# Splitting the edge-score projections into separate PSUM bank pairs, and the gate phase that reuses that space

A Trainium2 kernel in raw Bass, reviewed for correctness before it was run.

## The reference

~~~python
import numpy as np
import jax
import jax.numpy as jnp
def _softmax(x, axis=-1):
    return jax.nn.softmax(x, axis=axis)
def _gelu(x):
    return jax.nn.gelu(x, approximate=True)
def _silu(x):
    return jax.nn.silu(x)
def _sigmoid(x):
    return jax.nn.sigmoid(x)
def _layernorm(x, axis=-1, eps=1e-05):
    m = jnp.mean(x, axis=axis, keepdims=True)
    v = jnp.var(x, axis=axis, keepdims=True)
    return (x - m) / jnp.sqrt(v + eps)
def _scatter_add(tgt, idx, src, axis=0):
    return tgt.at[idx].add(src)
def _segment_sum(src, seg, n):
    return jax.ops.segment_sum(src, seg, n)
kernel_name = 'mk_gnn_resnorm_d1_gnn_r8_5285e3'
def setup_inputs(seed: int=0):
    np.random.seed(seed)
    _w = jnp.asarray
    def _rec_inputs():
        import jax
        import jax.numpy as jnp
        _gk = jax.random.key(seed)
        x = -0.000202 + 1 * jax.random.normal(jax.random.fold_in(_gk, 1), (6250, 128), jnp.float32)
        src = jax.random.randint(jax.random.fold_in(_gk, 2), (200000,), 0, 6250, jnp.int32)
        dst = jnp.minimum((6250 * jax.random.uniform(jax.random.fold_in(_gk, 3), (200000,)) ** 2.0).astype(jnp.int32), 49999)
        _o = jnp.argsort(dst, stable=True)
        src = src[_o]
        dst = dst[_o]
        return (x, src, dst)
    x, src, dst = _rec_inputs()
    def _L0_gnn_setup():
        import jax, jax.numpy as jnp
        import numpy as np
        LN_EPS = 1e-05
        N_NODES = 6250
        IN_DIM = 128
        OUT_DIM = 128
        N_EDGES = 100000
        def _ln(x, g, b):
            m = jnp.mean(x, axis=-1, keepdims=True)
            v = jnp.mean((x - m) ** 2, axis=-1, keepdims=True)
            return (x - m) * jax.lax.rsqrt(v + LN_EPS) * g + b
        key = jax.random.key(seed)
        ks = jax.random.split(key, 16)
        def lin(k, fan_in, fan_out):
            return jax.random.normal(k, (fan_in, fan_out), dtype=jnp.float32) / np.sqrt(fan_in)
        x = jax.random.normal(ks[0], (N_NODES, IN_DIM), dtype=jnp.float32)
        edge_index = jax.random.randint(ks[1], (2, N_EDGES), 0, N_NODES, dtype=jnp.int64)
        return {'x': x, 'edge_index': edge_index, 'W1': lin(ks[2], IN_DIM, OUT_DIM), 'b1': jnp.zeros((OUT_DIM,), jnp.float32), 'g1': jnp.ones((OUT_DIM,), jnp.float32), 'bt1': jnp.zeros((OUT_DIM,), jnp.float32), 'We1': lin(ks[3], 2 * OUT_DIM, OUT_DIM), 'be1': jnp.zeros((OUT_DIM,), jnp.float32), 'We2': lin(ks[4], OUT_DIM, 1), 'be2': jnp.zeros((1,), jnp.float32), 'Wn1': lin(ks[5], OUT_DIM, OUT_DIM), 'bn1': jnp.zeros((OUT_DIM,), jnp.float32), 'Wn2': lin(ks[6], OUT_DIM, 1), 'bn2': jnp.zeros((1,), jnp.float32), 'Wg': lin(ks[7], 2 * OUT_DIM, OUT_DIM), 'bg': jnp.zeros((OUT_DIM,), jnp.float32), 'g2': jnp.ones((OUT_DIM,), jnp.float32), 'bt2': jnp.zeros((OUT_DIM,), jnp.float32)}
    _L0_gnn_all = _L0_gnn_setup()
    _L0_gnn_in = {k: v for k, v in _L0_gnn_all.items() if k in ('W1', 'b1', 'g1', 'bt1', 'We1', 'be1', 'We2', 'be2', 'Wn1', 'bn1', 'Wn2', 'bn2', 'Wg', 'bg', 'g2', 'bt2')}
    del _L0_gnn_all
    return {'x': x, 'src': src, 'dst': dst, 'L0_gnn_W1': _L0_gnn_in['W1'], 'L0_gnn_b1': _L0_gnn_in['b1'], 'L0_gnn_g1': _L0_gnn_in['g1'], 'L0_gnn_bt1': _L0_gnn_in['bt1'], 'L0_gnn_We1': _L0_gnn_in['We1'], 'L0_gnn_be1': _L0_gnn_in['be1'], 'L0_gnn_We2': _L0_gnn_in['We2'], 'L0_gnn_be2': _L0_gnn_in['be2'], 'L0_gnn_Wn1': _L0_gnn_in['Wn1'], 'L0_gnn_bn1': _L0_gnn_in['bn1'], 'L0_gnn_Wn2': _L0_gnn_in['Wn2'], 'L0_gnn_bn2': _L0_gnn_in['bn2'], 'L0_gnn_Wg': _L0_gnn_in['Wg'], 'L0_gnn_bg': _L0_gnn_in['bg'], 'L0_gnn_g2': _L0_gnn_in['g2'], 'L0_gnn_bt2': _L0_gnn_in['bt2']}
def reference(x, src, dst, L0_gnn_W1, L0_gnn_b1, L0_gnn_g1, L0_gnn_bt1, L0_gnn_We1, L0_gnn_be1, L0_gnn_We2, L0_gnn_be2, L0_gnn_Wn1, L0_gnn_bn1, L0_gnn_Wn2, L0_gnn_bn2, L0_gnn_Wg, L0_gnn_bg, L0_gnn_g2, L0_gnn_bt2):
    import jax
    import jax.numpy as jnp
    def _L0_gnn_ref(x, edge_index, W1, b1, g1, bt1, We1, be1, We2, be2, Wn1, bn1, Wn2, bn2, Wg, bg, g2, bt2):
        import jax, jax.numpy as jnp
        import numpy as np
        LN_EPS = 1e-05
        N_NODES = 6250
        IN_DIM = 128
        OUT_DIM = 128
        N_EDGES = 100000
        def _ln(x, g, b):
            m = jnp.mean(x, axis=-1, keepdims=True)
            v = jnp.mean((x - m) ** 2, axis=-1, keepdims=True)
            return (x - m) * jax.lax.rsqrt(v + LN_EPS) * g + b
        n = x.shape[0]
        h = jax.nn.relu(_ln(x @ W1 + b1, g1, bt1))
        row, col = (edge_index[0], edge_index[1])
        h_src = h[row]
        ef = jnp.concatenate([h_src, h[col]], axis=1)
        edge_weights = jax.nn.sigmoid(jax.nn.relu(ef @ We1 + be1) @ We2 + be2)[:, 0]
        node_weights = jax.nn.sigmoid(jax.nn.relu(h @ Wn1 + bn1) @ Wn2 + bn2)[:, 0]
        _ = node_weights
        aggr = jax.ops.segment_sum(edge_weights[:, None] * h_src, col, num_segments=n)
        gate = jax.nn.sigmoid(jnp.concatenate([h, aggr], axis=-1) @ Wg + bg)
        h_new = gate * aggr + (1.0 - gate) * h
        return _ln(h_new, g2, bt2)
    edge_index = jnp.stack([src, dst])
    x = _layernorm(x + _L0_gnn_ref(x, edge_index, L0_gnn_W1, L0_gnn_b1, L0_gnn_g1, L0_gnn_bt1, L0_gnn_We1, L0_gnn_be1, L0_gnn_We2, L0_gnn_be2, L0_gnn_Wn1, L0_gnn_bn1, L0_gnn_Wn2, L0_gnn_bn2, L0_gnn_Wg, L0_gnn_bg, L0_gnn_g2, L0_gnn_bt2), axis=-1)
    return x
_drawn_inputs = setup_inputs
def setup_inputs(seed=0):
    import zlib
    import numpy as np
    out = dict(_drawn_inputs(seed))
    spreads = {'L0_gnn_b1': (0.0, 0.1),
     'L0_gnn_g1': (1.0, 0.2),
     'L0_gnn_bt1': (0.0, 0.1),
     'L0_gnn_be1': (0.0, 0.672),
     'L0_gnn_bn1': (0.0, 0.1),
     'L0_gnn_bg': (0.0, 0.321),
     'L0_gnn_g2': (1.0, 0.2),
     'L0_gnn_bt2': (0.0, 0.1)}
    factors = {}
    for name, (base, spread) in spreads.items():
        noise = np.random.default_rng([zlib.crc32(name.encode()), seed]).standard_normal(out[name].shape)
        drawn = base * np.exp(spread * noise) if base else spread * noise
        out[name] = jnp.asarray(drawn.astype(out[name].dtype))
    for name, factor in factors.items():
        out[name] = (out[name] * factor).astype(out[name].dtype)
    return out
~~~

## The kernel before

This version failed with a data race:

~~~text
PsumBankConflict: PSUM bank conflict (core 0): DVE READ(psum) and the earlier Activation READ(psum) both use PSUM bank 4, partitions 0-31, and nothing orders them: the earlier instruction is Activation instruction #38 and engine DVE is only synchronized with Activation instructions through #37. Two engines may not access one 2048-byte PSUM bank within the same 32-partition quadrant at the same time, reads included and whether or not their bytes overlap (here partitions 0-127 on Activation and 0-127 on DVE): the bank is one single-ported RAM per partition and the hardware does not arbitrate. On trn2 the NEFF runs to completion and NRT reports TRAINIUM_NC_ERROR_TYPE_PSUM_COLLISION (NRT_EXEC_COMPLETED_WITH_ERR, code 1004), a colliding read can return corrupted data and a colliding Activation or DVE write is mostly dropped; measured for every pairing of a PE write, an Activation read or write and a DVE read or write in one block, clean across quadrants and across banks. Order the two with a semaphore wait, or put them on different banks. (neuron-cc's scheduler fences such pairs, in a pass concourse does not run; Tile serializes the accesses to each PSUM bank.)
Prior Instruction I-600 : ACT Activation out=[dt.float32@region_set:R[Activation_tmp_598][[8192, 128], [1, 896]]] in=[dt.float32@psum_set+2048:[[4096, 128], [256, 7], [1, 128]], 0, 1, 0] func=ActivationFunctionType.Copy  update:S[a_set]++1
[cut]
~~~

~~~python
import concourse.bass as bass
from concourse import mybir
from contextlib import ExitStack
def gnn_layer(nc, x, src, dst, W1, b1, g1, bt1, We1, be1, We2, be2, Wg, bg, g2, bt2, out):
    f32, bf16, i32, u32 = mybir.dt.float32, mybir.dt.bfloat16, mybir.dt.int32, mybir.dt.uint32
    ALU, ACT, AX = mybir.AluOpType, mybir.ActivationFunctionType, mybir.AxisListType.X
    ds = bass.ds
    P = 128
    EPS = 1e-5
    N, D = x.shape
    E = src.shape[0]
    BLOCKS = -(-N // P)
    LAST = N - (BLOCKS - 1) * P
    STEP = 7
    STEPS = BLOCKS // STEP
    assert D == P and STEPS * STEP == BLOCKS and 96 < LAST < P
    BIG = P * BLOCKS - 1
    W = STEP * D
    TILES = 4
    SLOTS = 8
    HALF = SLOTS // 2
    AHEAD = 4
    GE = TILES * P
    GROUPS = -(-E // (GE * SLOTS)) * SLOTS
    ROUNDS = GROUPS // SLOTS
    RW = 2048
    RT, RG = RW // P, RW // GE
    ROWS = GROUPS * GE // RW
    FULL = E // RW
    REST = E - FULL * RW
    assert ROWS * RW == GROUPS * GE and 96 < ROWS <= P and FULL == ROWS - 1 and REST
    STAGED = HALF * TILES
    EDGE_TILES = GROUPS * TILES
    ctx = ExitStack()
    with ctx:
        def sb(name, shape, dt=f32):
            return ctx.enter_context(nc.sbuf_tensor(name, shape, dt))
        def sem(name):
            return ctx.enter_context(nc.semaphore(name))
        table = nc.dram_tensor("node_table", [BLOCKS * P, 2 * D], f32)
        x_all = sb("x_all", [P, BLOCKS, D])
        h_all = sb("h_all", [P, BLOCKS, D])
        aggr = sb("aggr", [P, BLOCKS, D])
        b_parts = sb("b_parts", [P, BLOCKS, 3, D], bf16)
        src_idx = sb("src_idx", [P, EDGE_TILES + SLOTS * TILES], i32)
        dst_col = sb("dst_col", [P, EDGE_TILES])
        region = sb("region", [P, SLOTS * TILES * 2 * D])
        src_rows = region[0:ROWS, 0:RW].bitcast(i32)
        dst_rows = region[0:ROWS, RW:2 * RW].bitcast(i32)
        src_rows_f = region[0:ROWS, 2 * RW:3 * RW]
        dst_rows_f = region[0:ROWS, 3 * RW:4 * RW]
        a_all = region[:, 0:BLOCKS * D].rearrange("p (b f) -> p b f", f=D)
        ring = region[:, :].rearrange("p (t f) -> p t f", f=2 * D)
        idx_stage = sb("idx_stage", [P, 2, STAGED], i32)
        onehot = sb("onehot", [P, 4 * GE], bf16)
        onehotT = sb("onehotT", [P, 2 * GE], bf16)
        weighted = sb("weighted", [P, GE])
        score = sb("score", [P, 2 * TILES])
        weight = sb("weight", [P, 2 * TILES])
        relu_dot = sb("relu_dot", [P, D])
        tmp = sb("tmp", [P, 2, W])
        gate = sb("gate", [P, W])
        stats = sb("stats", [P, STEP, 6])
        mv = sb("mv", [P, BLOCKS, 2])
        mv_step = sb("mv_step", [P, STEP, 2])
        sd = sb("sd", [P, BLOCKS])
        rstd = sb("rstd", [P, BLOCKS])
        ident = sb("ident", [P, P])
        ident_bf = sb("ident_bf", [P, P], bf16)
        iota_sb = sb("iota_sb", [P, P])
        neg_base = sb("neg_base", [P, BLOCKS])
        eps = sb("eps", [P, 1])
        w1_sb = sb("w1_sb", [P, D])
        we1_sb = sb("we1_sb", [P, 2 * D])
        wg_sb = sb("wg_sb", [P, 2, D])
        b1_bc, g1_bc, bt1_bc, be1_bc, we2_bc, bg_bc, g2_bc, bt2_bc = (
            sb(n, [P, D]) for n in ("b1_bc", "g1_bc", "bt1_bc", "be1_bc", "we2_bc", "bg_bc", "g2_bc", "bt2_bc"))
        be2_bc = sb("be2_bc", [P, 1])
        bounds = sb("bounds", [P, RG, 2], i32)
        extremes = sb("extremes", [P, RG, 2])
        group_bounds = sb("group_bounds", [1, GROUPS * 2], i32)
        spans = sb("spans", [1, GROUPS])
        zeros = sb("zeros", [1, GROUPS])
        visit_ends_f = sb("visit_ends_f", [1, GROUPS])
        visit_ends = sb("visit_ends", [1, AHEAD + GROUPS], i32)
        psum = ctx.enter_context(nc.psum_tensor("psum", [P, 4096], f32))
        ps_x = psum[:, 0:W]
        ps_h = psum[:, 1024:1024 + W]
        ps_ab = psum[:, 2048:2048 + 2 * W]
        BANK = 512
        ps_onehotT = psum[:, 0:2 * BANK].bitcast(bf16)
        ps_z = psum[:, 2 * BANK:4 * BANK]
        ps_sum = psum[:, 4 * BANK:6 * BANK]
        iota = psum[:, 6 * BANK:6 * BANK + P]
        x_in = [sem(f"x_in{i}") for i in range(STEPS)]
        x_ready = sem("x_ready")
        src_loaded = sem("src_loaded")
        dst_loaded = sem("dst_loaded")
        params_in = sem("params_in")
        pads_set = sem("pads_set")
        consts_zeroed = sem("consts_zeroed")
        consts_set = sem("consts_set")
        ident_bf_set = sem("ident_bf_set")
        src_cast = sem("src_cast")
        dst_cast = sem("dst_cast")
        cols_T = sem("cols_T")
        cols_out = sem("cols_out")
        extremes_set = sem("extremes_set")
        bounds_cast = sem("bounds_cast")
        bounds_set = sem("bounds_set")
        bounds_moved = sem("bounds_moved")
        ends_set = sem("ends_set")
        xT_psum = sem("xT_psum")
        xT_set = sem("xT_set")
        pre_psum = sem("pre_psum")
        pre_set = sem("pre_set")
        stats_set = sem("stats_set")
        mv_set = sem("mv_set")
        aggregated = sem("aggregated")
        dve_turn = sem("dve_turn")
        sd_set = sem("sd_set")
        rstd_set = sem("rstd_set")
        centred = sem("centred")
        normed = sem("normed")
        h_set = sem("h_set")
        hT_psum = sem("hT_psum")
        hT_set = sem("hT_set")
        ab_psum = sem("ab_psum")
        a_set = sem("a_set")
        b_set = sem("b_set")
        table_stored = sem("table_stored")
        hi_set = sem("hi_set")
        rest1_set = sem("rest1_set")
        mid_set = sem("mid_set")
        lo_set = sem("lo_set")
        edge_ready = sem("edge_ready")
        edges_done = sem("edges_done")
        xb_set = sem("xb_set")
        idx_staged = [sem(f"idx_staged{i}") for i in range(2)]
        gathered = [sem(f"gathered{i}") for i in range(SLOTS)]
        groups_ready = sem("groups_ready")
        slots_free = sem("slots_free")
        pool_turn = sem("pool_turn")
        onehot_set = sem("onehot_set")
        onehotT_psum = sem("onehotT_psum")
        onehotT_set = sem("onehotT_set")
        z_psum = sem("z_psum")
        score_set = sem("score_set")
        weight_set = sem("weight_set")
        weighted_set = sem("weighted_set")
        sum_psum = sem("sum_psum")
        aggr_set = sem("aggr_set")
        hgT_psum = sem("hgT_psum")
        hgT_set = sem("hgT_set")
        gate_psum = sem("gate_psum")
        gate_in = sem("gate_in")
        gate_set = sem("gate_set")
        diff_set = sem("diff_set")
        gated = sem("gated")
        mixed = sem("mixed")
        mv2_set = sem("mv2_set")
        sd2_set = sem("sd2_set")
        rstd2_set = sem("rstd2_set")
        centred2 = sem("centred2")
        y_set = sem("y_set")
        mv3_set = sem("mv3_set")
        sd3_set = sem("sd3_set")
        rstd3_set = sem("rstd3_set")
        out_set = sem("out_set")
        stored = sem("stored")
        LEAD = 3
        FIRST = 2
        PARAMS = 12
        def steps(t, i):
            return t[:, ds(i * STEP, STEP)]
        def step_bc(v):
            return v[:, :].unsqueeze(1).to_broadcast([P, STEP, D])
        def grid(t):
            return t.rearrange("p (b f) -> p b f", f=D)
        def group_blocks(eng, g):
            first = eng.value_load(group_bounds[0:1, ds(g * 2, 1)], min_val=0, max_val=BLOCKS - 1)
            past = eng.value_load(group_bounds[0:1, ds(g * 2 + 1, 1)], min_val=1, max_val=BLOCKS)
            return first, past
        block = ctx.enter_context(nc.Block())
        @block.sync
        def _(sp):
            x_blocks = x[0:(BLOCKS - 1) * P, :].rearrange("(b p) f -> p b f", p=P)
            for i in range(STEPS):
                n = STEP if i < STEPS - 1 else STEP - 1
                sp.dma_start(x_all[:, i * STEP:i * STEP + n, :],
                             x_blocks[:, i * STEP:i * STEP + n, :]).then_inc(x_in[i], 16)
            sp.wait_ge(pads_set, 3)
            sp.dma_start(x_all[0:LAST, BLOCKS - 1, :], x[(BLOCKS - 1) * P:N, :]).then_inc(x_in[STEPS - 1], 16)
            for i in range(STEPS):
                sp.wait_ge(x_in[i], 16 if i < STEPS - 1 else 32)
                sp.sem_inc(x_ready, 1)
            sp.wait_ge(bounds_set, 1)
            sp.dma_start(group_bounds[0:1, :], bounds[0:ROWS, :, :].rearrange("p g b -> p (g b)")).then_inc(bounds_moved, 16)
            tab = table[:, :].rearrange("(b p) f -> p b f", p=P)
            with sp.Fori(0, STEPS) as i:
                sp.wait_ge(h_set, i + 1)
                sp.dma_start(steps(tab, i)[:, :, D:2 * D], steps(h_all, i)).then_inc(table_stored, 16)
                sp.wait_ge(a_set, i + 1)
                sp.dma_start(steps(tab, i)[:, :, 0:D], steps(a_all, i)).then_inc(table_stored, 16)
            sp.wait_ge(cols_out, 8)
            sp.wait_ge(ends_set, 1)
            for half in range(2):
                sp.dma_start(idx_stage[:, half, :], src_idx[:, half * STAGED:(half + 1) * STAGED]).then_inc(idx_staged[half], 16)
            sp.sem_inc(slots_free, AHEAD)
            with sp.Fori(0, ROUNDS) as r:
                for k in range(SLOTS):
                    sp.wait_ge(gathered[k], (r + 1) * (16 * TILES))
                    sp.sem_inc(groups_ready, 1)
                    if k % HALF == HALF - 1:
                        half = k // HALF
                        sp.dma_start(idx_stage[:, half, :],
                                     src_idx[:, ds((r + 1) * (SLOTS * TILES) + half * STAGED, STAGED)]).then_inc(idx_staged[half], 16)
                    end = sp.value_load(visit_ends[0:1, ds(r * SLOTS + k, 1)], min_val=1, max_val=GROUPS * BLOCKS + LEAD)
                    sp.wait_ge(sum_psum, end)
                    sp.sem_inc(slots_free, 1)
            for half in range(2):
                sp.wait_ge(idx_staged[half], 16 * (ROUNDS + 1))
            out_blocks = out[0:(BLOCKS - 1) * P, :].rearrange("(b p) f -> p b f", p=P)
            with sp.Fori(0, STEPS - 1) as i:
                sp.wait_ge(out_set, i + 1)
                sp.dma_start(steps(out_blocks, i), steps(aggr, i)).then_inc(stored, 16)
            sp.wait_ge(out_set, STEPS)
            sp.dma_start(out_blocks[:, (STEPS - 1) * STEP:BLOCKS - 1, :], aggr[:, (STEPS - 1) * STEP:BLOCKS - 1, :]).then_inc(stored, 16)
            sp.dma_start(out[(BLOCKS - 1) * P:N, :], aggr[0:LAST, BLOCKS - 1, :]).then_inc(stored, 16)
            sp.wait_ge(stored, 16 * (STEPS + 1))
        @block.gpsimd
        def _(pool):
            pool.memset(src_idx[:, EDGE_TILES:], 0).then_inc(consts_set, 1)
            pool.memset(ident[:, :], 0.0).then_inc(consts_zeroed, 1)
            pool.memset(eps[:, :], EPS).then_inc(consts_set, 1)
            pool.iota(iota_sb[:, :], pattern=[[1, P]], base=0, channel_multiplier=0,
                      allow_small_or_imprecise_dtypes=True).then_inc(consts_set, 1)
            pool.iota(neg_base[:, :], pattern=[[-P, BLOCKS]], base=0, channel_multiplier=0,
                      allow_small_or_imprecise_dtypes=True).then_inc(consts_set, 1)
            pool.wait_ge(consts_zeroed, 1)
            pool.affine_select(out=ident[:, :], in_=ident[:, :], compare_op=ALU.not_equal, fill=1.0,
                               base=0, pattern=[[-1, P]], channel_multiplier=1).then_inc(consts_set, 1)
            pool.wait_ge(src_loaded, 32)
            pool.tensor_copy(src_rows_f, src_rows).then_inc(src_cast, 1)
            pool.wait_ge(params_in, 16 * PARAMS)
            pool.wait_ge(xT_psum, STEPS)
            with pool.Fori(0, STEPS) as i:
                pool.tensor_tensor(steps(x_all, i), steps(x_all, i), step_bc(bt2_bc), ALU.add).then_inc(xb_set, 1)
            pool.wait_ge(table_stored, 32 * STEPS)
            with pool.Fori(0, ROUNDS) as r:
                for k in range(SLOTS):
                    half, c = k // HALF, (k % HALF) * TILES
                    if k % HALF == 0:
                        pool.wait_ge(idx_staged[half], (r + 1) * 16)
                    pool.wait_ge(slots_free, r * SLOTS + (k + 1))
                    pool.sem_inc(pool_turn, 1)
                    for t in range(TILES):
                        pool.indirect_dma_start(
                            out=ring[:, k * TILES + t, :], out_offset=None, in_=table[:, :],
                            in_offset=bass.IndirectOffsetOnAxis(ap=idx_stage[:, half, c + t:c + t + 1].bitcast(u32), axis=0),
                        ).then_inc(gathered[k], 16)
            pool.wait_ge(edges_done, 1)
            with pool.Fori(0, STEPS) as i:
                pool.wait_ge(hgT_psum, i + 1)
                pool.tensor_tensor(steps(aggr, i), steps(aggr, i), steps(h_all, i), ALU.subtract).then_inc(diff_set, 1)
        @block.scalar
        def _(act):
            act.wait_ge(pads_set, 2)
            for rows, edges, loaded in ((dst_rows, dst, dst_loaded), (src_rows, src, src_loaded)):
                act.dma_start(rows[0:FULL, :], edges[0:FULL * RW].rearrange("(p e) -> p e", e=RW)).then_inc(loaded, 16)
                act.dma_start(rows[FULL:ROWS, 0:REST], edges[FULL * RW:E].rearrange("(p e) -> p e", p=1)).then_inc(loaded, 16)
            act.dma_start(w1_sb[:, :], W1[:, :]).then_inc(params_in, 16)
            act.dma_start(we1_sb[:, :].rearrange("k (c f) -> k c f", c=2), We1.rearrange("(c k) f -> k c f", c=2)).then_inc(params_in, 16)
            act.dma_start(wg_sb[:, :, :], Wg.rearrange("(c k) f -> k c f", c=2)).then_inc(params_in, 16)
            for dst_bc, v in ((b1_bc, b1), (g1_bc, g1), (bt1_bc, bt1), (be1_bc, be1), (we2_bc, We2.rearrange("f o -> (f o)")),
                              (bg_bc, bg), (g2_bc, g2), (bt2_bc, bt2), (be2_bc, be2)):
                n = v.shape[0]
                act.dma_start(dst_bc[:, :], v.rearrange("(o f) -> o f", o=1).to_broadcast([P, n])).then_inc(params_in, 16)
            act.wait_ge(consts_set, 5)
            act.activation(ident_bf[:, :], ident[:, :], ACT.Copy).then_inc(ident_bf_set, 1)
            act.wait_ge(dst_loaded, 32)
            act.activation(dst_rows_f, dst_rows, ACT.Copy).then_inc(dst_cast, 1)
            for n in range(8):
                rows, q = n // 4, n % 4
                act.wait_ge(cols_T, n + 1)
                ps = psum[:, 512 * n:512 * n + 4 * ROWS].rearrange("q (j p) -> q j p", j=4)
                col = (dst_col[:, :] if rows == 0 else src_idx[:, 0:EDGE_TILES]).rearrange("q (p j) -> q j p", j=RT)
                act.activation(col[:, 4 * q:4 * q + 4, :], ps, ACT.Copy).then_inc(cols_out, 1)
            with act.Fori(0, STEPS) as i:
                act.wait_ge(xT_psum, i + 1)
                act.activation(tmp[:, 0, :], ps_x, ACT.Copy).then_inc(xT_set, 1)
            act.wait_ge(mv_set, STEPS)
            act.activation(sd[:, :], mv[:, :, 1], ACT.Sqrt, bias=eps[:, 0:1]).then_inc(sd_set, 1)
            def relu_h(i, n):
                act.wait_ge(normed, n)
                act.activation(steps(h_all, i), steps(h_all, i), ACT.Relu).then_inc(h_set, 1)
            def hT_out(i, n):
                act.wait_ge(hT_psum, n)
                act.activation(tmp[:, 1, :], ps_x, ACT.Copy).then_inc(hT_set, 1)
            def a_out(i, n):
                act.wait_ge(ab_psum, n)
                act.activation(steps(a_all, i), ps_ab.rearrange("p (b c f) -> p b c f", c=2, f=D)[:, :, 0, :],
                               ACT.Copy).then_inc(a_set, 1)
            relu_h(0, 1)
            hT_out(0, 1)
            with act.Fori(0, STEPS - 1) as i:
                relu_h(i + 1, i + 2)
                a_out(i, i + 1)
                hT_out(i + 1, i + 2)
            a_out(STEPS - 1, STEPS)
            with act.Fori(0, STEPS) as i:
                act.wait_ge(b_set, i + 1)
                act.activation(steps(b_parts, i)[:, :, 0, :], steps(aggr, i), ACT.Copy).then_inc(hi_set, 1)
                act.wait_ge(rest1_set, i + 1)
                act.activation(steps(b_parts, i)[:, :, 1, :], steps(aggr, i), ACT.Copy).then_inc(mid_set, 1)
            act.sem_inc(onehotT_set, FIRST - 1 + LEAD)
            act.sem_inc(weight_set, FIRST - 2 + LEAD)
            act.sem_inc(weighted_set, FIRST - 2 + LEAD)
            act.wait_ge(bounds_moved, 16)
            act.wait_ge(edge_ready, 1)
            visit = act.alloc_register("act_visit")
            act.reg_mov(visit, FIRST)
            def weigh(v):
                act.wait_ge(score_set, v + LEAD)
                half = act.snap((v % 2) * TILES)
                act.activation(weight[:, ds(half, TILES)], score[:, ds(half, TILES)], ACT.Sigmoid, bias=be2_bc[:, 0:1]).then_inc(weight_set, 1)
                act.wait_ge(weight_set, v + LEAD)
                act.wait_ge(sum_psum, v - 1 + LEAD)
                for t in range(TILES):
                    last = act.activation(weighted[:, t * P:(t + 1) * P], onehot[:, ds((v % 4) * GE + t * P, P)],
                                          ACT.Copy, scale=weight[:, ds(half + t, 1)])
                last.then_inc(weighted_set, 1)
            with act.Fori(0, GROUPS) as g:
                first, past = group_blocks(act, g)
                with act.Fori(first, past) as b:
                    v = act.snap(visit, min_val=FIRST, max_val=FIRST + GROUPS * BLOCKS)
                    act.wait_ge(onehotT_psum, v + LEAD)
                    act.wait_ge(z_psum, v - 2 + LEAD)
                    act.activation(onehotT[:, ds((v % 2) * GE, GE)], ps_onehotT[:, ds((v % 2) * 2 * BANK, GE)], ACT.Copy).then_inc(onehotT_set, 1)
                    weigh(v - 1)
                    act.reg_add(visit, visit, 1)
            v = act.snap(visit, min_val=FIRST, max_val=FIRST + GROUPS * BLOCKS)
            weigh(v - 1)
            def transposes_out(i):
                act.wait_ge(hgT_psum, i + 1)
                act.activation(tmp[:, 0, :], ps_x, ACT.Copy)
                act.activation(tmp[:, 1, :], ps_h, ACT.Copy).then_inc(hgT_set, 1)
            def sigmoid_gate(i):
                act.wait_ge(gate_in, i + 1)
                act.activation(gate[:, :], ps_ab[:, 0:W], ACT.Sigmoid).then_inc(gate_set, 1)
            transposes_out(0)
            act.wait_ge(gate_psum, 1)
            transposes_out(1)
            sigmoid_gate(0)
            with act.Fori(1, STEPS - 1) as i:
                act.wait_ge(gate_psum, i + 1)
                transposes_out(i + 1)
                act.wait_ge(gated, i)
                sigmoid_gate(i)
            act.wait_ge(gated, STEPS - 1)
            sigmoid_gate(STEPS - 1)
            act.wait_ge(mv2_set, STEPS)
            act.activation(sd[:, :], mv[:, :, 1], ACT.Sqrt, bias=eps[:, 0:1]).then_inc(sd2_set, 1)
            act.wait_ge(mv3_set, STEPS)
            act.activation(sd[:, :], mv[:, :, 1], ACT.Sqrt, bias=eps[:, 0:1]).then_inc(sd3_set, 1)
        @block.tensor
        def _(pe):
            pe.wait_ge(consts_set, 5)
            pe.wait_ge(ident_bf_set, 1)
            for n in range(8):
                pe.wait_ge(dst_cast if n < 4 else src_cast, 1)
                rows = dst_rows_f if n < 4 else src_rows_f
                for j in range(4):
                    c = (4 * (n % 4) + j) * P
                    last = pe.transpose(psum[:, BANK * n + j * ROWS:BANK * n + (j + 1) * ROWS], rows[:, c:c + P], ident[0:ROWS, 0:ROWS])
                last.then_inc(cols_T, 1)
            def transpose_x(i, n):
                pe.wait_ge(x_ready, n)
                if n != 1:
                    pe.wait_ge(xT_set, n - 1)
                for t in range(STEP):
                    last = pe.transpose(ps_x[:, t * P:(t + 1) * P], x_all[:, i * STEP + t, :], ident[:, :])
                last.then_inc(xT_psum, 1)
            def product_x(i, n):
                pe.wait_ge(xT_set, n)
                if n != 1:
                    pe.wait_ge(pre_set, n - 1)
                for t in range(STEP):
                    last = pe.matmul(ps_h[:, t * P:(t + 1) * P], tmp[:, 0, t * P:(t + 1) * P], w1_sb[:, :], start=True, stop=True)
                last.then_inc(pre_psum, 1)
            pe.wait_ge(cols_out, 8)
            pe.wait_ge(params_in, 16 * PARAMS)
            for i in range(STEPS):
                transpose_x(i, i + 1)
                product_x(i, i + 1)
            def transpose_h(i, n):
                pe.wait_ge(h_set, n)
                if n != 1:
                    pe.wait_ge(hT_set, n - 1)
                for t in range(STEP):
                    last = pe.transpose(ps_x[:, t * P:(t + 1) * P], h_all[:, i * STEP + t, :], ident[:, :])
                last.then_inc(hT_psum, 1)
            def product_h(i, n):
                pe.wait_ge(hT_set, n)
                if n != 1:
                    pe.wait_ge(a_set, n - 1)
                    pe.wait_ge(b_set, n - 1)
                for t in range(STEP):
                    last = pe.matmul(ps_ab[:, t * 2 * D:(t + 1) * 2 * D], tmp[:, 1, t * P:(t + 1) * P], we1_sb[:, :], start=True, stop=True)
                last.then_inc(ab_psum, 1)
            transpose_h(0, 1)
            for i in range(STEPS):
                if i + 1 < STEPS:
                    transpose_h(i + 1, i + 2)
                product_h(i, i + 1)
            pe.sem_inc(onehotT_psum, FIRST - 1 + LEAD)
            pe.sem_inc(z_psum, FIRST - 1 + LEAD)
            pe.sem_inc(sum_psum, FIRST - 3 + LEAD)
            pe.wait_ge(bounds_moved, 16)
            pe.wait_ge(edge_ready, 1)
            visit, slot_1, slot_2 = (pe.alloc_register(f"pe_{n}") for n in ("visit", "slot_1", "slot_2"))
            pe.reg_mov(visit, FIRST)
            pe.reg_mov(slot_1, 0)
            pe.reg_mov(slot_2, 0)
            def held(slot_reg):
                return pe.snap(slot_reg, min_val=0, max_val=SLOTS - 1)
            def sum_rows(v, slot):
                pe.wait_ge(weighted_set, v + LEAD)
                pe.wait_ge(aggr_set, v - 2 + LEAD)
                for t in range(TILES):
                    last = pe.matmul(ps_sum[:, ds((v % 2) * BANK, D)], weighted[:, t * P:(t + 1) * P],
                                     region[:, ds(slot * (TILES * 2 * D) + (t * 2 * D + D), D)], start=(t == 0), stop=(t == TILES - 1))
                last.then_inc(sum_psum, 1)
            with pe.Fori(0, GROUPS) as g:
                first, past = group_blocks(pe, g)
                slot = pe.snap(g % SLOTS, min_val=0, max_val=SLOTS - 1)
                with pe.Fori(first, past) as b:
                    v = pe.snap(visit, min_val=FIRST, max_val=FIRST + GROUPS * BLOCKS)
                    pe.wait_ge(onehot_set, v + LEAD)
                    pe.wait_ge(onehotT_set, v - 2 + LEAD)
                    for t in range(TILES):
                        last = pe.transpose(ps_onehotT[:, ds((v % 2) * 2 * BANK + t * P, P)], onehot[:, ds((v % 4) * GE + t * P, P)], ident_bf[:, :])
                    last.then_inc(onehotT_psum, 1)
                    before = held(slot_2)
                    pe.wait_ge(groups_ready, g + 1)
                    sum_rows(v - 2, before)
                    pe.wait_ge(score_set, v - 2 + LEAD)
                    pe.matmul(ps_z[:, ds((v % 2) * BANK, GE)].rearrange("p (t f) -> p t f", f=D), ident[:, :], ring[:, ds(slot * TILES, TILES), 0:D], start=True, stop=False)
                    pe.wait_ge(onehotT_set, v + LEAD)
                    for t in range(TILES):
                        for k in range(3):
                            last = pe.matmul(ps_z[:, ds((v % 2) * BANK + t * D, D)], onehotT[:, ds((v % 2) * GE + t * P, P)],
                                             b_parts[:, ds(b, 1), k, :], start=False, stop=(t == TILES - 1 and k == 2))
                    last.then_inc(z_psum, 1)
                    pe.reg_mov(slot_2, slot_1)
                    pe.reg_mov(slot_1, slot)
                    pe.reg_add(visit, visit, 1)
            v = pe.snap(visit, min_val=FIRST, max_val=FIRST + GROUPS * BLOCKS)
            before_2, before_1 = held(slot_2), held(slot_1)
            sum_rows(v - 2, before_2)
            sum_rows(v - 1, before_1)
            pe.wait_ge(edges_done, 1)
            def transpose_both(i, n):
                if n != 1:
                    pe.wait_ge(hgT_set, n - 1)
                for ps, t_all in ((ps_x, aggr), (ps_h, h_all)):
                    for t in range(STEP):
                        last = pe.transpose(ps[:, t * P:(t + 1) * P], t_all[:, i * STEP + t, :], ident[:, :])
                last.then_inc(hgT_psum, 1)
            def gate_product(i, n):
                pe.wait_ge(hgT_set, n)
                if n != 1:
                    pe.wait_ge(gate_set, n - 1)
                for t in range(STEP):
                    pe.matmul(ps_ab[:, t * D:(t + 1) * D], tmp[:, 1, t * P:(t + 1) * P], wg_sb[:, 0, :], start=True, stop=False)
                    last = pe.matmul(ps_ab[:, t * D:(t + 1) * D], tmp[:, 0, t * P:(t + 1) * P], wg_sb[:, 1, :], start=False, stop=True)
                last.then_inc(gate_psum, 1)
            transpose_both(0, 1)
            for i in range(STEPS):
                if i + 1 < STEPS:
                    transpose_both(i + 1, i + 2)
                gate_product(i, i + 1)
        @block.vector
        def _(dve):
            dve.memset(src_rows[96:ROWS, :], 0).then_inc(pads_set, 1)
            dve.memset(dst_rows[96:ROWS, :], BIG).then_inc(pads_set, 1)
            dve.memset(x_all[96:P, BLOCKS - 1, :], 0.0).then_inc(pads_set, 1)
            dve.memset(zeros[:, :], 0.0)
            dve.memset(onehot[:, :], 0.0)
            dve.memset(weighted[:, :], 0.0)
            dve.memset(visit_ends[:, 0:AHEAD], 1)
            dve.wait_ge(dst_loaded, 32)
            ext = extremes[0:ROWS, :, :]
            by_group = dst_rows.rearrange("p (g e) -> p g e", e=GE)
            dve.tensor_reduce(ext[:, :, 0], by_group, AX, ALU.min)
            dve.tensor_reduce(ext[:, :, 1], by_group, AX, ALU.max).then_inc(extremes_set, 1)
            dve.wait_ge(extremes_set, 1)
            dve.tensor_copy(bounds[0:ROWS, :, 0], ext[:, :, 0])
            dve.tensor_scalar(bounds[0:ROWS, :, 1], ext[:, :, 1], float(P), None, ALU.add).then_inc(bounds_cast, 1)
            dve.wait_ge(bounds_cast, 1)
            dve.tensor_scalar(bounds[0:ROWS, :, :], bounds[0:ROWS, :, :], 7, None, ALU.arith_shift_right).then_inc(bounds_set, 1)
            def statistics(t, i, done, n, prior):
                dve.sem_inc(dve_turn, 1)
                for c in range(STEP):
                    last = dve.bn_stats(stats[:, c, :], t[:, ds(i * STEP + c, 1), :])
                last.then_inc(stats_set, 1)
                dve.wait_ge(stats_set, prior + n)
                dve.sem_inc(dve_turn, 1)
                for c in range(STEP):
                    last = dve.bn_aggr(mv_step[:, c, :], stats[:, c, :])
                last.then_inc(aggregated, 1)
                dve.wait_ge(aggregated, prior + n)
                dve.tensor_copy(steps(mv, i), mv_step[:, :, :]).then_inc(done, 1)
            dve.wait_ge(params_in, 16 * PARAMS)
            with dve.Fori(0, STEPS) as i:
                dve.wait_ge(pre_psum, i + 1)
                dve.tensor_tensor(steps(h_all, i), grid(ps_h), step_bc(b1_bc), ALU.add).then_inc(pre_set, 1)
                dve.wait_ge(pre_set, i + 1)
                statistics(h_all, i, mv_set, i + 1, 0)
            dve.wait_ge(bounds_moved, 16)
            both = group_bounds[0:1, :].rearrange("p (g b) -> p g b", b=2)
            dve.tensor_tensor(spans[:, :], both[:, :, 1], both[:, :, 0], ALU.subtract).then_inc(bounds_cast, 1)
            dve.wait_ge(bounds_cast, 2)
            dve.tensor_tensor_scan(visit_ends_f[:, :], spans[:, :], zeros[:, :], float(FIRST - 1 + LEAD), ALU.add, ALU.add).then_inc(bounds_cast, 1)
            dve.wait_ge(bounds_cast, 3)
            dve.tensor_copy(visit_ends[:, AHEAD:], visit_ends_f[:, :]).then_inc(ends_set, 1)
            dve.wait_ge(sd_set, 1)
            dve.reciprocal(rstd[:, :], sd[:, :]).then_inc(rstd_set, 1)
            dve.wait_ge(rstd_set, 1)
            def normalise(t, i, scale_bc, shift, centred_n, done):
                for c in range(STEP):
                    b = i * STEP + c
                    last = dve.scalar_tensor_tensor(t[:, ds(b, 1), :], t[:, ds(b, 1), :], mv[:, ds(b, 1), 0], scale_bc[:, :].unsqueeze(1),
                                                    ALU.subtract, ALU.mult)
                last.then_inc(centred, 1)
                dve.wait_ge(centred, centred_n)
                for c in range(STEP):
                    b = i * STEP + c
                    last = dve.scalar_tensor_tensor(t[:, ds(b, 1), :], t[:, ds(b, 1), :], rstd[:, ds(b, 1)], shift(b), ALU.mult, ALU.add)
                last.then_inc(done, 1)
            def norm_h(i, n):
                normalise(h_all, i, g1_bc, lambda b: bt1_bc[:, :].unsqueeze(1), n, normed)
            def b_out(i, n):
                dve.wait_ge(ab_psum, n)
                dve.tensor_tensor(steps(aggr, i), ps_ab.rearrange("p (b c f) -> p b c f", c=2, f=D)[:, :, 1, :], step_bc(be1_bc), ALU.add).then_inc(b_set, 1)
            norm_h(0, 1)
            with dve.Fori(0, STEPS - 1) as i:
                norm_h(i + 1, i + 2)
                b_out(i, i + 1)
            b_out(STEPS - 1, STEPS)
            with dve.Fori(0, STEPS) as i:
                dve.wait_ge(hi_set, i + 1)
                dve.tensor_tensor(steps(aggr, i), steps(aggr, i), steps(b_parts, i)[:, :, 0, :], ALU.subtract).then_inc(rest1_set, 1)
                dve.wait_ge(mid_set, i + 1)
                dve.tensor_tensor(steps(b_parts, i)[:, :, 2, :], steps(aggr, i), steps(b_parts, i)[:, :, 1, :], ALU.subtract).then_inc(lo_set, 1)
            dve.wait_ge(lo_set, STEPS)
            dve.wait_ge(a_set, STEPS)
            dve.memset(aggr[:, :, :], 0.0)
            dve.memset(ps_z[:, BANK:2 * BANK], 0.0)
            dve.wait_ge(consts_set, 5)
            dve.tensor_copy(iota, iota_sb[:, :]).then_inc(edge_ready, 1)
            dve.wait_ge(edge_ready, 1)
            dve.wait_ge(cols_out, 8)
            dve.sem_inc(onehot_set, FIRST - 1 + LEAD)
            dve.sem_inc(score_set, FIRST - 2 + LEAD)
            dve.sem_inc(aggr_set, FIRST - 3 + LEAD)
            visit, block_1, block_2 = (dve.alloc_register(f"dve_{n}") for n in ("visit", "block_1", "block_2"))
            dve.reg_mov(visit, FIRST)
            dve.reg_mov(block_1, 0)
            dve.reg_mov(block_2, 0)
            def score_edges(v):
                dve.wait_ge(z_psum, v + LEAD)
                for t in range(TILES):
                    last = dve.scalar_tensor_tensor(relu_dot[:, :], ps_z[:, ds((v % 2) * BANK + t * D, D)], 0.0, we2_bc[:, :], ALU.max, ALU.mult,
                                                    accum_out=score[:, ds((v % 2) * TILES + t, 1)])
                last.then_inc(score_set, 1)
            def add_sums(v, block_reg):
                b = dve.snap(block_reg, min_val=0, max_val=BLOCKS - 1)
                dve.wait_ge(sum_psum, v + LEAD)
                dve.wait_ge(aggr_set, v - 1 + LEAD)
                own = aggr[:, :, :].rearrange("p b f -> p (b f)")[:, ds(b * D, D)]
                dve.tensor_tensor(own, own, ps_sum[:, ds((v % 2) * BANK, D)], ALU.add).then_inc(aggr_set, 1)
            with dve.Fori(0, GROUPS) as g:
                first, past = group_blocks(dve, g)
                with dve.Fori(first, past) as b:
                    v = dve.snap(visit, min_val=FIRST, max_val=FIRST + GROUPS * BLOCKS)
                    dve.wait_ge(weighted_set, v - 4 + LEAD)
                    for t in range(TILES):
                        last = dve.tensor_scalar(onehot[:, ds((v % 4) * GE + t * P, P)], iota, dst_col[:, ds(g * TILES + t, 1)], neg_base[:, ds(b, 1)],
                                                 ALU.subtract, ALU.is_equal)
                    last.then_inc(onehot_set, 1)
                    score_edges(v - 1)
                    add_sums(v - 2, block_2)
                    dve.reg_mov(block_2, block_1)
                    dve.reg_mov(block_1, b)
                    dve.reg_add(visit, visit, 1)
            v = dve.snap(visit, min_val=FIRST, max_val=FIRST + GROUPS * BLOCKS)
            score_edges(v - 1)
            add_sums(v - 2, block_2)
            add_sums(v - 1, block_1)
            dve.wait_ge(aggr_set, v - 1 + LEAD)
            dve.sem_inc(edges_done, 1)
            def bias_gate(i, n):
                dve.wait_ge(gate_psum, n)
                dve.tensor_tensor(grid(ps_ab[:, 0:W]), grid(ps_ab[:, 0:W]), step_bc(bg_bc), ALU.add).then_inc(gate_in, 1)
            def mix(i, n):
                dve.wait_ge(diff_set, n)
                dve.wait_ge(gate_set, n)
                dve.tensor_tensor(steps(aggr, i), steps(aggr, i), grid(gate[:, :]), ALU.mult).then_inc(gated, 1)
                dve.wait_ge(gated, n)
                dve.tensor_tensor(steps(aggr, i), steps(aggr, i), steps(h_all, i), ALU.add).then_inc(mixed, 1)
                dve.wait_ge(mixed, n)
                statistics(aggr, i, mv2_set, n, STEPS)
            bias_gate(0, 1)
            with dve.Fori(0, STEPS - 1) as i:
                mix(i, i + 1)
                bias_gate(i + 1, i + 2)
            mix(STEPS - 1, STEPS)
            dve.wait_ge(sd2_set, 1)
            dve.reciprocal(rstd[:, :], sd[:, :]).then_inc(rstd_set, 1)
            dve.wait_ge(rstd_set, 2)
            dve.wait_ge(xb_set, STEPS)
            with dve.Fori(0, STEPS) as i:
                normalise(aggr, i, g2_bc, lambda b: x_all[:, ds(b, 1), :], i + (STEPS + 1), y_set)
            dve.wait_ge(y_set, STEPS)
            with dve.Fori(0, STEPS) as i:
                statistics(aggr, i, mv3_set, i + 1, 2 * STEPS)
            dve.wait_ge(sd3_set, 1)
            dve.reciprocal(rstd[:, :], sd[:, :]).then_inc(rstd_set, 1)
            dve.wait_ge(rstd_set, 3)
            with dve.Fori(0, STEPS) as i:
                for c in range(STEP):
                    b = i * STEP + c
                    last = dve.tensor_scalar(aggr[:, ds(b, 1), :], aggr[:, ds(b, 1), :], mv[:, ds(b, 1), 0], rstd[:, ds(b, 1)],
                                             ALU.subtract, ALU.mult)
                last.then_inc(out_set, 1)
_INS = ["x", "src", "dst", "L0_gnn_W1", "L0_gnn_b1", "L0_gnn_g1", "L0_gnn_bt1", "L0_gnn_We1", "L0_gnn_be1", "L0_gnn_We2",
        "L0_gnn_be2", "L0_gnn_Wg", "L0_gnn_bg", "L0_gnn_g2", "L0_gnn_bt2"]
def kernel(**inputs):
    import numpy as _np
    import concourse.bacc as _bacc
    from concourse import mybir as _mybir
    from concourse.bass_utils import run_bass_kernel_spmd as _run
    nc = _bacc.Bacc("TRN2", target_bir_lowering=False, num_devices=1)
    arrays, args = {}, []
    for name in _INS:
        a = _np.ascontiguousarray(inputs[name])
        arrays[f"in_{name}_dram"] = a
        args.append(nc.dram_tensor(f"in_{name}_dram", a.shape, _mybir.dt.from_np(a.dtype), kind="ExternalInput").ap())
    args.append(nc.dram_tensor("out_0_dram", arrays["in_x_dram"].shape, _mybir.dt.float32, kind="ExternalOutput").ap())
    gnn_layer(nc, *args)
    r = _run(nc, [arrays], core_ids=[0])
    return r.results[0]["out_0_dram"]
~~~

## The change

The two halves of the edge projection, `h @ We1[:D]` and `h @ We1[D:]`, used to lie interleaved in one four-bank PSUM area, which ScalarE and VectorE evacuated at the same time. The change gives each half its own area: `ps_a` on banks 4-5 for ScalarE and `ps_b` on banks 6-7 for VectorE. The matmul against `we1_sb` becomes two 128-column matmuls per block. The gate phase uses `ps_a` in place of the first part of the old area, and the two evacuations stay concurrent.

~~~diff
--- before.py
+++ after.py
@@ -85,9 +85,10 @@
         visit_ends = sb("visit_ends", [1, AHEAD + GROUPS], i32)
         psum = ctx.enter_context(nc.psum_tensor("psum", [P, 4096], f32))
         ps_x = psum[:, 0:W]
         ps_h = psum[:, 1024:1024 + W]
-        ps_ab = psum[:, 2048:2048 + 2 * W]
+        ps_a = psum[:, 2048:2048 + W]
+        ps_b = psum[:, 3072:3072 + W]
         BANK = 512
         ps_onehotT = psum[:, 0:2 * BANK].bitcast(bf16)
         ps_z = psum[:, 2 * BANK:4 * BANK]
         ps_sum = psum[:, 4 * BANK:6 * BANK]
@@ -298,10 +299,9 @@
                 act.wait_ge(hT_psum, n)
                 act.activation(tmp[:, 1, :], ps_x, ACT.Copy).then_inc(hT_set, 1)
             def a_out(i, n):
                 act.wait_ge(ab_psum, n)
-                act.activation(steps(a_all, i), ps_ab.rearrange("p (b c f) -> p b c f", c=2, f=D)[:, :, 0, :],
-                               ACT.Copy).then_inc(a_set, 1)
+                act.activation(steps(a_all, i), grid(ps_a), ACT.Copy).then_inc(a_set, 1)
             relu_h(0, 1)
             hT_out(0, 1)
             with act.Fori(0, STEPS - 1) as i:
                 relu_h(i + 1, i + 2)
@@ -346,9 +346,9 @@
                 act.activation(tmp[:, 0, :], ps_x, ACT.Copy)
                 act.activation(tmp[:, 1, :], ps_h, ACT.Copy).then_inc(hgT_set, 1)
             def sigmoid_gate(i):
                 act.wait_ge(gate_in, i + 1)
-                act.activation(gate[:, :], ps_ab[:, 0:W], ACT.Sigmoid).then_inc(gate_set, 1)
+                act.activation(gate[:, :], ps_a, ACT.Sigmoid).then_inc(gate_set, 1)
             transposes_out(0)
             act.wait_ge(gate_psum, 1)
             transposes_out(1)
             sigmoid_gate(0)
@@ -405,9 +405,10 @@
                 if n != 1:
                     pe.wait_ge(a_set, n - 1)
                     pe.wait_ge(b_set, n - 1)
                 for t in range(STEP):
-                    last = pe.matmul(ps_ab[:, t * 2 * D:(t + 1) * 2 * D], tmp[:, 1, t * P:(t + 1) * P], we1_sb[:, :], start=True, stop=True)
+                    for c, ps in enumerate((ps_a, ps_b)):
+                        last = pe.matmul(ps[:, t * D:(t + 1) * D], tmp[:, 1, t * P:(t + 1) * P], we1_sb[:, c * D:(c + 1) * D], start=True, stop=True)
                 last.then_inc(ab_psum, 1)
             transpose_h(0, 1)
             for i in range(STEPS):
                 if i + 1 < STEPS:
@@ -471,10 +472,10 @@
                 pe.wait_ge(hgT_set, n)
                 if n != 1:
                     pe.wait_ge(gate_set, n - 1)
                 for t in range(STEP):
-                    pe.matmul(ps_ab[:, t * D:(t + 1) * D], tmp[:, 1, t * P:(t + 1) * P], wg_sb[:, 0, :], start=True, stop=False)
-                    last = pe.matmul(ps_ab[:, t * D:(t + 1) * D], tmp[:, 0, t * P:(t + 1) * P], wg_sb[:, 1, :], start=False, stop=True)
+                    pe.matmul(ps_a[:, t * D:(t + 1) * D], tmp[:, 1, t * P:(t + 1) * P], wg_sb[:, 0, :], start=True, stop=False)
+                    last = pe.matmul(ps_a[:, t * D:(t + 1) * D], tmp[:, 0, t * P:(t + 1) * P], wg_sb[:, 1, :], start=False, stop=True)
                 last.then_inc(gate_psum, 1)
             transpose_both(0, 1)
             for i in range(STEPS):
                 if i + 1 < STEPS:
@@ -541,9 +542,9 @@
             def norm_h(i, n):
                 normalise(h_all, i, g1_bc, lambda b: bt1_bc[:, :].unsqueeze(1), n, normed)
             def b_out(i, n):
                 dve.wait_ge(ab_psum, n)
-                dve.tensor_tensor(steps(aggr, i), ps_ab.rearrange("p (b c f) -> p b c f", c=2, f=D)[:, :, 1, :], step_bc(be1_bc), ALU.add).then_inc(b_set, 1)
+                dve.tensor_tensor(steps(aggr, i), grid(ps_b), step_bc(be1_bc), ALU.add).then_inc(b_set, 1)
             norm_h(0, 1)
             with dve.Fori(0, STEPS - 1) as i:
                 norm_h(i + 1, i + 2)
                 b_out(i, i + 1)
@@ -601,9 +602,9 @@
             dve.wait_ge(aggr_set, v - 1 + LEAD)
             dve.sem_inc(edges_done, 1)
             def bias_gate(i, n):
                 dve.wait_ge(gate_psum, n)
-                dve.tensor_tensor(grid(ps_ab[:, 0:W]), grid(ps_ab[:, 0:W]), step_bc(bg_bc), ALU.add).then_inc(gate_in, 1)
+                dve.tensor_tensor(grid(ps_a), grid(ps_a), step_bc(bg_bc), ALU.add).then_inc(gate_in, 1)
             def mix(i, n):
                 dve.wait_ge(diff_set, n)
                 dve.wait_ge(gate_set, n)
                 dve.tensor_tensor(steps(aggr, i), steps(aggr, i), grid(gate[:, :]), ALU.mult).then_inc(gated, 1)
~~~

## The check

The check is the build for the chip, then a run in the instruction-level simulator with its race detector on. The run must end, and the outputs must be finite and agree with the reference within bounds. The ways it can end:

A. it passes
B. a data race: two accesses to the same memory (SBUF, PSUM or DRAM) that nothing orders, a PSUM bank conflict among them
C. a semaphore race: a wait that different increments can meet, or an increment or clear that is not ordered with a wait and can change what the wait sees
D. deadlock or hang: instructions wait on each other for ever, whether the build finds the cycle, the simulator stops, or the run times out
E. NaN or inf turns up in an output or on the way
F. wrong values: finite, but they differ from the reference by more than the check allows
G. a read of memory that was never written or still holds another tile's data, or an access out of bounds
H. the build refuses the kernel: no space, an operand or instruction that the hardware rules do not allow, or a check of the builder such as low-precision accumulation
I. the chip stops the program with an error

## The review, before the run

**Geometry.** `W` is 7·128 = 896. `ps_a` covers columns 2048-2943, which is banks 4 and 5. `ps_b` covers 3072-3967, which is banks 6 and 7. Each 128-column output stays inside one bank, since t=3 ends at 2560 or 3584. The area ends before 4096.

**The reported conflict.** `a_out` now reads only banks 4-5 and `b_out` only banks 6-7, so the unordered ACT and DVE reads share no bank. The Trainium skill's "PSUM — Partial Sum Buffer" page makes bank × quadrant the unit of conflict, reads included, so separate banks suffice.

**product_h.**
- `last` is the final `ps_b` matmul. PE completes in order, so `ab_psum` also covers `ps_a`.
- Reuse waits for both `a_set` and `b_set` at n-1. The first use follows `cols_out` ≥ 8.
- `we1_sb[:, c * D:(c + 1) * D]` matches the `k (c f)` load: c=0 is the source half, c=1 the destination half.
- Every matmul is its own start/stop group, so clearing a bank's bits harms no open sum.
- ACT waits for `ab_psum` in `a_out(i)` before `hT_out(i+1)` overwrites `tmp[:, 1]`.
- `grid(ps_a)` and `grid(ps_b)` are [128, 7, 128], as are the `steps(...)` operands.

**Handover to the edge phase.** This phase lies past the earlier stop, so it needs a fresh trace.
- `iota` goes into bank 6, now a `ps_b` bank. DVE has waited for `ab_psum` 7, and ACT never reads that bank in these phases.
- DVE waits for `a_set` 7 before `edge_ready`, and PE waits for `edge_ready` before `ps_sum` reuses banks 4-5.
- PE waited for `hT_set` 7 before banks 0-1 are reused.

**Edge loop.** ACT reads banks 0-1. DVE reads 2-3, 4-5 and 6. The two sets are disjoint. PE against each reader:
- Transposes at visit v wait for `onehotT_set` v-2+3.
- `ps_z` waits for `score_set` v-2+3.
- `ps_sum` for u waits for `aggr_set` u-2+3.

The seeds fit FIRST=2, LEAD=3. `onehotT_psum`, `z_psum`, `onehotT_set` and `onehot_set` start at 4. `weight_set`, `weighted_set` and `score_set` start at 3. `sum_psum` and `aggr_set` start at 2. Visits 0 and 1 then run on zeroed `weighted`, `onehot` and bank 3.

`onehot` has four buffers, freed by `weighted_set` v-4+3. By then ACT has also waited for the transposes of v-3. A `score` half is rewritten only after `z_psum`, which PE reaches after `weighted_set` for the earlier user.

**Gathers.** GROUPS is 392 and ROUNDS 49. Group G needs `slots_free` ≥ G+1, which SP grants after group G-8 has been summed. The last visit of group j gives `sum_psum` = cumulative spans + 4, equal to the scan's value. A sum lags two visits while SP looks four groups back, so no cycle forms.

**Gate phase.** Banks 4-5 pass from PE (`gate_psum`) to DVE (`gate_in`) to ACT (`gate_set`) and back to PE. ACT reads banks 0-3 in `transposes_out`, ordered by `hgT_psum` and `hgT_set`. `tmp` is rewritten only after `gate_psum`. Each start=True group closes before the next begins in its bank. Pool's subtraction waits for `hgT_psum`, and `mix` waits for `diff_set`.

**Tail.** `centred` uses the offset 7, and `stats_set` and `aggregated` use the offsets 7 and 14, that match their increments. `stored` reaches 16·8. `mv` and `sd` are protected by `sd_set`, `sd2_set` and `sd3_set`.

**Numerics.** `b_parts` splits b three ways in bf16. Sums, gathers and statistics are fp32. `h + gate * (aggr - h)` equals the reference blend. Padded edges land on node 6271, which is not stored.

**Least trusted place.** The edge loop deserves the least trust, because its ordering is mostly transitive across three engines and the earlier run ended before it. Each chain above closes on a wait in the code.

Chances: A 0.86, B 0.05, C 0.02, D 0.02, E 0.01, F 0.02, G 0.01, H 0.01, I 0.00

Forecast: A

## The result

The version failed with a data race.

~~~text
RaceCondition: Single-core race (core 0)
WRITE(relu_dot) without proper synchronization with prior op WRITE(relu_dot) which is DVE instruction #255, but this WRITE is only synchronized with DVE instructions through #250.
Prior Instruction I-2278 : DVE TensorScalarPtr out=[dt.float32@relu_dot_set:[[128, 128], [1, 128]], dt.float32@score_set:R[DVE_tmp_2276][[8, 128], [1, 1]]] in=[dt.float32@psum_set:R[DVE_tmp_2285][[4096, 128], [1, 128]], 0, dt.float32@we2_bc_set:[[128, 128], [1, 128]]] op0=AluOpType.max reverse0=False op1=AluOpType.mult reverse1=False apply_transpose=False is_tensor_scalar_addr=False is_scalar_tensor_tensor=True is_tensor_tensor_scan=False negate_second_output=False 
Current Instruction I-2293 : DVE TensorScalarPtr out=[dt.float32@relu_dot_set:[[128, 128], [1, 128]], dt.float32@score_set:R[DVE_tmp_2291][[8, 128], [1, 1]]] in=[dt.float32@psum_set:R[DVE_tmp_2298][[4096, 128], [1, 128]], 0, dt.float32@we2_bc_set:[[128, 128], [1, 128]]] op0=AluOpType.max reverse0=False op1=AluOpType.mult reverse1=False apply_transpose=False is_tensor_scalar_addr=False is_scalar_tensor_tensor=True is_tensor_tensor_scan=False negate_second_output=False 
~~~

## The repair

A later version passed the same check. Against the failing version:

~~~diff
--- before.py
+++ after.py
@@ -57,7 +57,7 @@
         weighted = sb("weighted", [P, GE])
         score = sb("score", [P, 2 * TILES])
         weight = sb("weight", [P, 2 * TILES])
-        relu_dot = sb("relu_dot", [P, D])
+        relu_dot = sb("relu_dot", [P, 2 * GE], bf16)
         tmp = sb("tmp", [P, 2, W])
         gate = sb("gate", [P, W])
         stats = sb("stats", [P, STEP, 6])
@@ -572,7 +572,7 @@
             def score_edges(v):
                 dve.wait_ge(z_psum, v + LEAD)
                 for t in range(TILES):
-                    last = dve.scalar_tensor_tensor(relu_dot[:, :], ps_z[:, ds((v % 2) * BANK + t * D, D)], 0.0, we2_bc[:, :], ALU.max, ALU.mult,
+                    last = dve.scalar_tensor_tensor(relu_dot[:, ds((v % 2) * GE + t * D, D)], ps_z[:, ds((v % 2) * BANK + t * D, D)], 0.0, we2_bc[:, :], ALU.max, ALU.mult,
                                                     accum_out=score[:, ds((v % 2) * TILES + t, 1)])
                 last.then_inc(score_set, 1)
             def add_sums(v, block_reg):
~~~

## Which parts matter

Each of these was run through the same check:

- only the part of the repair at lines 60 to 60 (from `relu_dot = sb("relu_dot", [P, D])`) of the failing version: was refused by the build ("AssertionError: scalar_tensor_tensor free size mismatch: AP[0] has 1024 elements per partition, AP[1] has 128 elements per partition /   line 652, in kernel: gnn_layer(nc, *args) /   line 484, in gnn_layer: @block.vector")
- only the part of the repair at lines 575 to 575 (from `last = dve.scalar_tensor_tensor(relu_dot[:, :], ps_z[:, ds((v % 2) * B`) of the failing version: was refused by the build ("IndexError: For AP AP { tensor: Py(0x7f17270f5300), offset: Int(0), ap: BoxedI64Pairs([[128, 128], [1, 128]]), const_val: None, runtime_checks: RuntimeChecks(None), dep_tracking_offset: None }, index DynSlice(start=RuntimeValue(val=BinaryOp(left=RuntimeValue(val=BinaryOp(left=RuntimeValue(val=BinaryOp(left=RuntimeValue(val=RegisterHandle(name="DVE_DVE_dve_visit_snap_2204", engine=DVE), min_val=2, max_val=19210, guaranteed_mod_val=0, out_of_modulus=1), right=RuntimeValue(val=-1, min_val=-1, max_val=-1, guaranteed_mod_val=0, out_of_modulus=-1), op=add), mi")

## Why

**The fault.** `relu_dot = sb("relu_dot", [P, D])` holds 128 columns. `score_edges` runs four instructions, `for t in range(TILES)`, and each writes all of `relu_dot[:, :]`. Only the fourth increments a semaphore (`last.then_inc(score_set, 1)`), and nothing waits between the four. The detector requires an ordering edge even for these two writes by the same engine, DVE. These two writes have none.

**Where it strikes.** The message's numbers match a count of the DVE compute instructions from the top of the vector block, with semaphore and register operations left out:

- 7 memsets, 2 reduces and 3 bounds operations make 12.
- Seven trips of one add plus `statistics` (7 + 7 + 1) add 112, giving 124.
- Spans, scan, copy and reciprocal bring it to 128.
- Seven `norm_h` of 14 and seven `b_out` bring it to 233.
- The split of b into bf16 parts adds 14, giving 247.
- Two memsets make 249, and `dve.tensor_copy(iota, iota_sb[:, :])` is #250.

The first visit's four one-hot writes are then #251 to #254. Tile t=0 of the first `score_edges(v - 1)` is #255, and t=1 is the write that is refused.

DVE is synchronized with itself only through #250 because its last effective wait on its own work is `dve.wait_ge(edge_ready, 1)`, which covers the iota copy. In the first visit v = 2, so `score_edges(1)` waits for `z_psum` ≥ 1 + 3 = 4. The seed `pe.sem_inc(z_psum, FIRST - 1 + LEAD)` supplies exactly 4. The `weighted_set` wait for 1 is also met by a seed. Neither wait adds an edge to later DVE work.

**What the repair does.** The buffer becomes `[P, 2 * GE]`, 1024 columns, and the write goes to `(v % 2) * GE + t * D`. The four tiles of a visit now write disjoint columns, so the reported pair no longer overlaps.

The two halves matter across visits. `score_edges(v)` waits for PE's visit v. That visit waited for `score_set` at `v - 2 + LEAD`, so the last user of the same half is ordered. It does not cover visit v-1, whose score instructions follow the one-hot writes of visit v on DVE. By this reasoning a single set of four slots would race between neighbouring visits (not run).

Both repair lines are needed to build. The new buffer alone fails with a free size mismatch (1024 against 128), and the new index alone fails with an `IndexError`. Neither run reached the race, so together they show only that the two lines depend on each other.

The repair removes the overlap and does not hide it. Since no line reads `relu_dot`, it satisfies the detector's rule and rescues no value. The `bf16` dtype plays no part in the ordering; it halves the space, and the result that is used goes to fp32 `score` through `accum_out`. Keeping fp32, or a semaphore wait between tiles, is not run.

**What is unrelated.** The `ps_a`/`ps_b` split did not create this: `relu_dot` and its loop are the same in the version before. That version stopped earlier, at the bank conflict. The new run got past those evacuations and then met this pair.

**Not settled.** The detector's numbering rule is not printed, though both numbers fit the count exactly.

## On a chip

Probably only the checker objects. No instruction reads `relu_dot`, so the order of its writes cannot reach the output, and each tile's `accum_out` goes to its own column of `score`. This rests on the code; no chip run is shown.

## The review in hindsight

The review's forecast was A, with 0.05 for B. It rightly put least trust in the edge loop, "the earlier run ended before it", and its account of the PSUM split agrees with the run getting past those evacuations.

"Each chain above closes on a wait in the code" is not refuted for the chains listed, since the later version passed with them unchanged; what went wrong is that the list was incomplete. It names `ps_z`, `ps_sum`, `onehot`, `weighted` and `score`, but `relu_dot` never appears. For `scalar_tensor_tensor` the review followed the accumulator output (`score` half) and left out the main output of the same instruction. In the edge loop it traced cross-engine handovers and did not ask whether consecutive writes on one engine need an edge.

The code showed the fault before any run. `relu_dot[:, :]` stands inside `for t in range(TILES)` with neither `t` nor `v` in its index, and only `last` signals. The same kernel waits on DVE's own progress elsewhere, as in `dve.wait_ge(centred, centred_n)` and `dve.wait_ge(aggregated, prior + n)`, which hints that same-engine order has to be stated.

## What to carry to other kernels

List every output of every instruction outside PE, including a throwaway main output beside an `accum_out`, and check that its index moves with the loop or that a wait or an explicit drain separates the writes. This race detector refuses two unordered writes of the same bytes by DVE even when nothing reads them. When a scratch buffer is rotated, count from the waits how many visits back the ordering reaches, and give it slots for at least that many visits. After a fix to an early failure, trace the code beyond the old stopping point as if it were new, since the failed run has not checked it.
